# A change to a kernel

A Trainium2 kernel in raw Bass. Each change is traced through the code before it is run; then its result is given, and at the end why.

## The inputs

From the reference program:

~~~python
kernel_name = 'mk_perceiver_d2_seqx_r8_82b5a5'
~~~

The reference program's inputs, by name, type and shape:

~~~text
x: float32 [2, 128, 128]
ctx_1024: float32 [2, 2048, 128]
fside_BxSxS2_0: float32 [2, 128, 2048]
mask_1xSxS2_if1: int32 [1, 128, 2048]
mask_BxSxS2_ik1: int32 [2, 128, 2048]
L0_xattn_Wq: float32 [128, 128]
L0_xattn_bq: float32 [128]
L0_xattn_Wk: float32 [128, 128]
L0_xattn_bk: float32 [128]
L0_xattn_Wv: float32 [128, 128]
L0_xattn_bv: float32 [128]
L0_xattn_Wo: float32 [128, 128]
L0_xattn_bo: float32 [128]
L0_attn_W_write: float32 [128, 128]
L0_attn_W_read: float32 [128, 128]
L0_attn_decay: float32 []
L0_attn_log_alpha: float32 []
L0_ffn_w_gate: float32 [8, 128]
L0_ffn_w_fc: float32 [8, 64, 128]
L0_ffn_w_proj: float32 [8, 128, 64]
L1_xattn_wq_k: float32 [128, 128]
L1_xattn_wq_b: float32 [128]
L1_xattn_wk_k: float32 [128, 128]
L1_xattn_wk_b: float32 [128]
L1_xattn_wv_k: float32 [128, 128]
L1_xattn_wv_b: float32 [128]
L1_xattn_wo_k: float32 [128, 128]
L1_xattn_wo_b: float32 [128]
L1_attn_W_qkv: float32 [384, 128]
L1_attn_b_qkv: float32 [384]
L1_ffn_norm_g: float32 [128]
L1_ffn_norm_b: float32 [128]
L1_ffn_slot_g: float32 [128]
L1_ffn_slot_b: float32 [128]
L1_ffn_scale: float32 [1]
L1_ffn_slot_embeds: float32 [16, 64, 128]
L1_ffn_Wg: float32 [16, 128, 256]
L1_ffn_bg: float32 [16, 256]
L1_ffn_Wu: float32 [16, 128, 256]
L1_ffn_bu: float32 [16, 256]
L1_ffn_Wd: float32 [16, 256, 128]
L1_ffn_bd: float32 [16, 128]
~~~

## The kernel

This version passes the check below. Parts that the changes do not touch are left out, as marked.

~~~python
from contextlib import ExitStack
import concourse.bass as bass
from concourse import mybir
ALU = mybir.AluOpType
ACT = mybir.ActivationFunctionType
AX_X = mybir.AxisListType.X
F32 = mybir.dt.float32
BF16 = mybir.dt.bfloat16
I32 = mybir.dt.int32
B, N, D, T = 2, 128, 128, 2048
C = T // 128
HALF = T // 2
HEADS, DH = 16, 8
PARTS = 3
ROWS = PARTS * PARTS * DH
E0, I0 = 8, 64
E1, SLOTS, F1 = 16, 64, 256
NS = E1 * SLOTS
PAIRS = E1 // 2
EPS = 1e-5
MASKED = 1e9
CAUSAL = 1e30
FAR = 3e38
ITEMS = B * HEADS
WARM_UP = 8
F0, F1, F2, F3, F4, F5 = 0,0,0,0,0,0
SE_ITEM = 18
RING = 4
S0_SCALE = float(D) ** -0.5
S1_SCALE = float(DH) ** -0.5
START = (("ident", 128), ("x", B * D))
FIRST = (("wq_t", 128), ("wk_t", 128), ("wv_t", 128), ("wo", 128), ("bo_rows", 128),
         ("bq", 1), ("bk", 1), ("bv", 1), ("decay", 1), ("log_alpha", 1), ("wk1_b", 1))
SECOND = (("wk1", 128), ("wv1", 128), ("steps", 128), ("causal", 128), ("ww_t", 128), ("wr_t", 128),
          ("wgate_t", E0), ("lower", E0 * E0), ("wfc_t", E0 * I0), ("wproj_t", E0 * I0))
THIRD = (("wv1_b_rows", 128), ("wq1", 128), ("wo1", 128), ("wo1_b_rows", 128), ("wqkv_t", 384), ("bv_rows", 128), ("future", 128),
         ("select", 4 * DH), ("norm_g_rows", 128), ("norm_b_rows", 128), ("bg", 2 * E1), ("bu", 2 * E1),
         ("wq1_b", 1), ("bq_self", 1), ("bk_self", 1), ("norm_g", 1), ("norm_b", 1), ("slot_g", 1), ("slot_b", 1), ("scale", 1))
SIGNALS = """
start_in first_in second_in third_in ctxt_in0 ctxt_in1 ctxr_in mask0_in mask1_in0 mask1_in1 g_in0 g_in1 slots_in wg_in wu_in wd_in bd_in
ones_set dve_chain pool_chain mask0_ready spread_ready
var_ready rstd_ready xn_ready xnt_psum xnt_ready
fold_src fold_psum fold_ready qp_psum qp_ready row_psum xb_ready
mask1_ready s0_psum s0_masked s0_args s0_exp pt0_psum pt0_ready o0_psum o0_ready y0_psum x_ready
kp_psum kp_copied k_parts k_saved0 k_saved1 keys_in0 keys_in1 keys_in2 keys_in3 vp_psum v_copied v_ready
decay_exp decay_one decay_log v0_psum v0_ready st_psum sm_ready rd_psum rd_ready ro_psum
h0_psum rl_psum logits_max router_exp gates_ready gelu0_ready hw_ready ht_psum ht_ready f0_psum
q1_psum q_parts qr_psum queries_ready q_saved0 q_saved1 queries_in0 queries_in1
scores_psum scores_masked exp_ready pt_psum pt_copied pg_dve pg_pool pv_psum heads_copied heads_psum
at_ready att_psum att_ready wo_psum
q2_psum k2_psum v2_psum q2_ready k2_ready v2_ready gain_ready cs_psum cs_masked cs_exp pst_psum pst_ready ys_psum
se_rstd se_ready se_psum set_ready xf_ready xft_ready
ln_psum ln_max combine_exp ls_psum ls_max dispatch_exp dispatch_ready dt_psum dt_dve dt_act ct_psum ct_dve ct_act
sl_psum slots_ready g_psum u_psum gate_ready hmid_ready eo_psum eo_ready y_psum out_ready out_saved
""".split()
def columns(packed, names):
    views, at = {}, 0
    for name, n in names:
        views[name] = packed[:, at:at + n]
        at += n
    return views
def build(nc, a, out, k_dram, q_dram):
    with ExitStack() as ctx:
        def sb(name, shape, dt=F32):
            return ctx.enter_context(nc.sbuf_tensor(name, shape, dt))
        s = {name: ctx.enter_context(nc.semaphore(name)) for name in SIGNALS}
        keys_in = [s[f"keys_in{i}"] for i in range(RING)]
        start = sb("start", [128, sum(n for _, n in START)])
        first = sb("first", [128, sum(n for _, n in FIRST)])
        second = sb("second", [128, T])
        third = sb("third", [128, sum(n for _, n in THIRD)])
        w = {**columns(start, START), **columns(first, FIRST), **columns(second, SECOND), **columns(third, THIRD)}
        ident = w["ident"]
        ones = sb("ones", [128, 128])
        minus_half = sb("minus_half", [128, 8])
        ctx_t = sb("ctx_t", [128, B, T])
        ctx_r = sb("ctx_r", [128, B, C, D])
        g_t = sb("g_t", [128, B, C, N])
        mask1 = sb("mask1", [128, B, T])
        k_parts = sb("k_parts", [128, PARTS, B, T], BF16)
        keys = sb("keys", [ROWS, RING, T], BF16)
        queries = sb("queries", [ROWS, B, HEADS, N], BF16)
        v = sb("v", [128, B, C, D])
        lg = sb("lg", [128, 2, T])
        pg = sb("pg", [128, 2, T])
        pc = sb("pc", [128, 2, 512])
        se_t = sb("se_t", [128, NS])
        ring = [lg[:, 0, :], lg[:, 1, :], second[:, :]]
        mask0 = g_t[:, 1].rearrange("p c n -> p (c n)")
        k_full = [pc[:, :, :].rearrange("p a n -> p (a n)"), se_t[:, :]]
        se = se_t[:, :].rearrange("p (k d) -> p k d", d=D)
        spread = sb("spread", [128, 4, 5 * PARTS * DH], BF16)
        wg = ctx_t[:, :, :].rearrange("p b t -> p (b t)").rearrange("p (e f) -> p e f", e=E1)
        wu = ctx_r[:, :, :, :].rearrange("p b c d -> p (b c d)").rearrange("p (e f) -> p e f", e=E1)
        kw = k_parts[:, :, :, :].rearrange("p a b t -> p (a b t)").bitcast(F32)
        wd = kw[:, 0:E1 * 2 * D].rearrange("p (e k o) -> p e k o", e=E1, k=2)
        bd = kw[:, E1 * 2 * D:E1 * 2 * D + PAIRS * D].rearrange("p (k o) -> p k o", k=PAIRS)
        x = [w["x"].rearrange("p (b d) -> p b d", b=B)] + [sb(f"x{i}", [128, B, D])[:, :, :] for i in range(1, 6)]
        xb = sb("xb", [128, B, D])
        xn = sb("xn", [128, B, D])
        xnt = sb("xnt", [128, B, N + 2])
        stats = sb("stats", [128, 8, 6])
        mv = sb("mv", [128, 8, 2])
        ve = sb("ve", [128, 8])
        rstd = sb("rstd", [128, 8])
        folds = sb("folds", [128, 388])
        wob = sb("wob", [128, 128])
        t0 = sb("t0", [128, B * N])
        t1 = sb("t1", [128, B * N])
        t2 = sb("t2", [128, B * N])
        q_split = sb("q_split", [128, PARTS, B * N], BF16)
        heads_sb = sb("heads_sb", [128, 256])
        cols = sb("cols", [128, 96])
        m0 = cols[:, 0:4]
        flag, nflag, bias0, m0c, den0, rinv0 = (cols[:, 4 + 2 * i:6 + 2 * i] for i in range(6))
        rowc = cols[:, 16:18]
        bqbk = cols[:, 18:19]
        alpha, lgam, e1col = cols[:, 19:20], cols[:, 20:21], cols[:, 21:22]
        m2, den2, rinv2 = cols[:, 22:24], cols[:, 24:26], cols[:, 26:28]
        m_c, den_c, rinv_c = cols[:, 28:30], cols[:, 30:32], cols[:, 32:34]
        sg, sbias = cols[:, 34:35], cols[:, 35:36]
        scratch = cols[:, 78:79]
        mn = cols[:, 72:78]
        d_max, d_sum = cols[:, 40:56], cols[:, 56:72]
        den1 = sb("den1", [128, ITEMS])
        rinv1 = sb("rinv1", [128, ITEMS])
        router = sb("router", [128, 8, B * E0])
        versus = sb("versus", [128, 3, B * E0 * E0])
        ps = ctx.enter_context(nc.psum_tensor("ps", [128, 8, 512], F32))
        def wide(slot):
            return ps[:, 2 * slot:2 * slot + 2, :].rearrange("p a n -> p (a n)")
        combine = lg[:, 0, :].rearrange("p (b k n) -> p b k n", b=B, k=PAIRS)
        combine_t = lg[:, 1, :].rearrange("p (b k n) -> p b k n", b=B, k=PAIRS)
        dispatch_t = pg[:, 0, :].rearrange("p (k n) -> p k n", k=16)
        dispatch = pg[:, 1, :].rearrange("p (b n) -> p b n", b=B)
        slots_t = mask1[:, 0, :].rearrange("p (e b n) -> p e b n", e=E1, b=B)
        hmid = mask1[:, 1, 0:1024].rearrange("p (s k n) -> p s k n", s=4, k=2)
        eo = mask1[:, 1, 1024:1536].rearrange("p (s b n) -> p s b n", s=2, b=B)
        gate_h = mask1[:, 1, 1536:2048].rearrange("p (s k n) -> p s k n", s=2, k=2)
        hid = lg[:, 0, 0:1024]
        hid_t = lg[:, 1, 0:1024].rearrange("p (b k n) -> p b k n", b=B, k=4)
        def dispatch_group(g):
            return dispatch.rearrange("p b (k n) -> p k b n", n=128)[:, 2 * g:2 * g + 2]
        def bank_group(g):
            return ps[:, 4 + g, :].rearrange("p (k b n) -> p k b n", k=2, b=B)
        def xt(b):
            return xnt[:, b, 1:N + 1]
        xt2 = xnt[:, :, 1:N + 1]
        block = ctx.enter_context(nc.Block())
        @block.sync
        def _(sp):
            sp.dma_start(start[:, :], a["start"]).then_inc(s["start_in"], 16)
            sp.dma_start(first[:, :], a["first"]).then_inc(s["first_in"], 16)
            sp.dma_start(ctx_t[:, 0, :], a["ctx_t"][:, 0, :]).then_inc(s["ctxt_in0"], 16)
            sp.dma_start(mask0.bitcast(I32), a["mask0"]).then_inc(s["mask0_in"], 16)
            sp.dma_start(ctx_t[:, 1, :], a["ctx_t"][:, 1, :]).then_inc(s["ctxt_in1"], 16)
            sp.dma_start(second[:, 0:sum(n for _, n in SECOND)], a["second"]).then_inc(s["second_in"], 16)
            sp.dma_start(ctx_r[:, :, :, :], a["ctx_r"]).then_inc(s["ctxr_in"], 16)
            sp.dma_start(third[:, :], a["third"]).then_inc(s["third_in"], 16)
            def load_mask(b):
                sp.dma_start(mask1[:, b, :].bitcast(I32), a["mask1"][:, b, :]).then_inc(s[f"mask1_in{b}"], 16)
            def load_group(b):
                sp.dma_start(g_t[:, b], a["g_t"][:, b]).then_inc(s[f"g_in{b}"], 16)
            def save_keys(b):
                sp.wait_ge(s["k_parts"], 2 * b + 2)
                for p in range(PARTS):
                    sp.dma_start(k_dram[b, :, p], k_parts[:, p, b, :]).then_inc(s[f"k_saved{b}"], 16)
            def load_keys(i):
                b, h = i // HEADS, i % HEADS
                if i >= RING:
                    sp.wait_ge(s["scores_psum"], 2 * (i - RING) + 2)
                sp.dma_start(keys[:, i % RING, :], k_dram[b, h].rearrange("p d t -> (p d) t").unsqueeze(0)
                             .to_broadcast([PARTS, PARTS * DH, T])).then_inc(keys_in[i % RING], 16)
            load_mask(0)
            load_group(0)
            load_mask(1)
            sp.wait_ge(s["s0_masked"], 4)
            load_group(1)
            save_keys(0)
            sp.wait_ge(s["k_saved0"], 16 * PARTS)
            for i in range(RING):
                load_keys(i)
            save_keys(1)
            def save_queries(b):
                for r in range(PARTS):
                    sp.dma_start(q_dram[r, b].rearrange("d h n -> h d n"), q_split[:, r, b * N:(b + 1) * N])                      .then_inc(s[f"q_saved{b}"], 16)
            def load_queries(b, heads, signal):
                sp.wait_ge(s[f"q_saved{b}"], 16 * PARTS)
                for r in range(PARTS):
                    sp.dma_start(queries[PARTS * DH * r:PARTS * DH * (r + 1), b, heads, :].rearrange("r h n -> r (h n)"),
                                 q_dram[r, b][:, heads].rearrange("d h n -> d (h n)").unsqueeze(0)
                                 .to_broadcast([PARTS, DH, (heads.stop - heads.start) * N])).then_inc(signal, 16)
            sp.wait_ge(s["q_parts"], PARTS)
            save_queries(0)
            load_queries(0, slice(HEADS // 2, HEADS), s["queries_in0"])
            save_queries(1)
            sp.wait_ge(s["k_saved1"], 16 * PARTS)
            sp.wait_ge(s["vp_psum"], 4)
            sp.wait_ge(s["o0_psum"], 2)
            half_e = [slice(0, E1 // 2), slice(E1 // 2, E1)]
            extra = [(se, a["slots"], "slots_in")]
            extra += [(wg[:, h], a["wg"][:, h], "wg_in") for h in half_e]
            extra += [(wu[:, h], a["wu"][:, h], "wu_in") for h in half_e]
            extra += [(wd[:, h], a["wd"][:, h], "wd_in") for h in half_e]
            extra += [(bd, a["bd"], "bd_in")]
            for i in range(RING, ITEMS):
                load_keys(i)
                if i == RING:
                    load_queries(1, slice(0, HEADS), s["queries_in1"])
                if i % 3 == 0 and i // 3 - 2 < len(extra):
                    to, frm, signal = extra[i // 3 - 2]
                    sp.dma_start(to, frm).then_inc(s[signal], 16)
            sp.wait_ge(s["out_ready"], 2)
            sp.dma_start(out.rearrange("b n d -> n b d"), x[4]).then_inc(s["out_saved"], 16)
            sp.wait_ge(s["out_saved"], 16)
        @block.gpsimd
        def _(pool):
            chain = [0]
            def link(ins):
                chain[0] += 1
                ins.then_inc(s["pool_chain"], 1)
                pool.wait_ge(s["pool_chain"], chain[0])
            def inverse_root(k, n=B):
                pool.wait_ge(s["var_ready"], k + 1)
                pool.tensor_tensor(rstd[:, 0:n], ve[:, 0:n], minus_half[:, 0:n], ALU.pow).then_inc(s["rstd_ready"], 1)
            link(pool.memset(minus_half[:, :], -0.5))
# ... lines 227 to 232 left out
            def split(kb):
                b, half = kb // 2, kb % 2
                part = [k_parts[:, p, b, half * HALF:(half + 1) * HALF] for p in range(PARTS)]
                rest = k_full[kb % 2]
                pool.wait_ge(s["kp_copied"], kb + 1)
                link(pool.tensor_tensor(rest, rest, part[0], ALU.subtract))
                link(pool.tensor_scalar(part[1], rest, 1.0, 0.0, ALU.mult, ALU.add))
                pool.tensor_tensor(part[2], rest, part[1], ALU.subtract).then_inc(s["k_parts"], 1)
            def widen_mask(b):
                pool.wait_ge(s[f"mask1_in{b}"], 16)
                pool.tensor_scalar(mask1[:, b, :], mask1[:, b, :].bitcast(I32), -MASKED, MASKED, ALU.mult, ALU.add)\
                    .then_inc(s["mask1_ready"], 1)
            def bias_values(vb):
                b, half = vb // 2, vb % 2
                pool.wait_ge(s["v_copied"], vb + 1)
                rows = v[:, b, half * 8:half * 8 + 8, :]
                pool.tensor_tensor(rows, rows, w["wv1_b_rows"].unsqueeze(1).to_broadcast([128, 8, D]), ALU.add)\
                    .then_inc(s["v_ready"], 1)
# ... lines 251 to 296 left out
            def copy_keys(kb):
                b, half = kb // 2, kb % 2
                act.wait_ge(s["kp_psum"], kb + 1)
                if kb >= 2:
                    act.wait_ge(s["k_parts"], kb - 1)
                act.activation(k_full[kb % 2], wide(kb % 2), ACT.Identity, bias=w["wk1_b"])
                act.activation(k_parts[:, 0, b, half * HALF:(half + 1) * HALF], wide(kb % 2), ACT.Identity,
                               bias=w["wk1_b"]).then_inc(s["kp_copied"], 1)
            def copy_values(vb):
                b, half = vb // 2, vb % 2
                act.wait_ge(s["vp_psum"], vb + 1)
                act.activation(v[:, b, half * 8:half * 8 + 8, :].rearrange("p c d -> p (c d)"), wide(vb % 2), ACT.Copy)\
                   .then_inc(s["v_copied"], 1)
# ... lines 310 to 319 left out
            def copy_queries(g):
                act.wait_ge(s["qr_psum"], g + 1)
                act.activation(queries[:, 0, 4 * g:4 * g + 4, :].rearrange("r h n -> r (h n)"), ps[0:ROWS, 4 + g, :],
                               ACT.Copy).then_inc(s["queries_ready"], 1)
            copy_queries(0)
            copy_queries(1)
            def exponentials(i):
                act.wait_ge(s["scores_masked"], 2 * i + 2)
                act.activation(ring[i % 3], ring[i % 3], ACT.Exp, bias=mn[:, 2 * (i % 3) + 1:2 * (i % 3) + 2],
                               scale=-1.0, accum_out=den1[:, i:i + 1]).then_inc(s["exp_ready"], 1)
            def copy_quarter(i, n):
                act.wait_ge(s["pt_psum"], 4 * i + 2 * n + 2)
                if i > 0:
                    act.wait_ge(s["pg_pool"], 2 * (i - 1) + n + 1)
                act.activation(pc[:, n, :], ps[:, 7 if n else 5, :], ACT.Copy).then_inc(s["pt_copied"], 1)
            def copy_heads(g):
                act.wait_ge(s["pv_psum"], 2 * g + 2)
                if g:
                    act.wait_ge(s["heads_psum"], g)
                act.activation(heads_sb[:, :], ps[:, 6, 0:256], ACT.Copy).then_inc(s["heads_copied"], 1)
# ... lines 340 to 371 left out
            def gate(e):
                act.wait_ge(s["g_psum"], e + 1)
                if e >= 2:
                    act.wait_ge(s["hmid_ready"], 2 * (e - 1))
                for k in range(2):
                    act.activation(gate_h[:, e % 2, k, :], ps[:, 4 + e % 2, k * 128:(k + 1) * 128], ACT.Gelu,
                                   bias=w["bg"][:, 2 * e + k:2 * e + k + 1]).then_inc(s["gate_ready"], 1)
# ... lines 379 to 387 left out
            def link(ins):
                chain[0] += 1
                ins.then_inc(s["dve_chain"], 1)
                dve.wait_ge(s["dve_chain"], chain[0])
            def step(ins):
                chain[0] += 1
                ins.then_inc(s["dve_chain"], 1)
# ... lines 395 to 409 left out
            def keep_transpose(k):
                dve.wait_ge(s["xnt_psum"], k + 1)
                dve.tensor_copy(xt2, ps[:, 6, 0:256].rearrange("p (b n) -> p b n", b=B)).then_inc(s["xnt_ready"], 1)
            dve.wait_ge(s["start_in"], 16)
            def fold_sources():
                dve.wait_ge(s["first_in"], 16)
                dve.tensor_tensor(t2[:, 0:1], w["bq"], w["bk"], ALU.mult).then_inc(s["fold_src"], 1)
                dve.tensor_scalar(wob[:, :], w["wo"], w["bv"], None, ALU.mult).then_inc(s["fold_src"], 1)
# ... lines 418 to 457 left out
            def end_cross_attention(b):
                dve.wait_ge(s["y0_psum"], b + 1)
                link(dve.scalar_tensor_tensor(out=x[1][:, b, :], in0=ps[:, 7, b * N:(b + 1) * N],
                                              scalar=rinv0[:, b:b + 1], in1=xb[:, b, :], op0=ALU.mult, op1=ALU.add))
# ... lines 462 to 465 left out
            def zero_future():
                dve.wait_ge(s["decay_log"], 2)
                link(dve.tensor_tensor(w["steps"], w["steps"], w["causal"], ALU.mult))
# ... lines 469 to 485 left out
            def by_batch(t):
                return t.rearrange("p (b e) -> p b e", b=B)
            def over_rest(t):
                return t.unsqueeze(2).to_broadcast([128, B, E0])
# ... lines 490 to 517 left out
            def next_bias():
                dve.tensor_tensor(sg, w["slot_g"], w["scale"], ALU.mult).then_inc(s["gain_ready"], 1)
                dve.tensor_tensor(sbias, w["slot_b"], w["scale"], ALU.mult).then_inc(s["gain_ready"], 1)
# ... lines 521 to 544 left out
            def by_group(i, n):
                q = 2 * n
                if i % HEADS == 0:
                    dve.wait_ge(s[f"g_in{i // HEADS}"], 16)
                dve.wait_ge(s["pt_psum"], 4 * i + q + 1)
                if n == 0 and i >= 2:
                    dve.wait_ge(s["pv_psum"], i - 1)
                g = g_t[:, i // HEADS].rearrange("p c n -> p (c n)")[:, q * 512:(q + 1) * 512]
                dve.tensor_tensor(pg[:, i % 2, q * 512:(q + 1) * 512], ps[:, 4, :], g, ALU.mult)\
                   .then_inc(s["pg_dve"], 1)
# ... lines 555 to 620 left out
            def scale_dispatch(g):
                dve.wait_ge(s["dispatch_exp"], g + 1)
                group = slice(4 * g, 4 * g + 4)
                link(dve.reciprocal(d_sum[:, group], d_sum[:, group]))
                dve.tensor_tensor(dispatch_t[:, group, :], dispatch_t[:, group, :],
                                  d_sum[:, group].unsqueeze(2).to_broadcast([128, 4, N]), ALU.mult)\
                   .then_inc(s["dispatch_ready"], 1)
            def keep_dispatch(g):
                dve.wait_ge(s["dt_psum"], g + 1)
                dve.tensor_copy(dispatch_group(g), bank_group(g)).then_inc(s["dt_dve"], 1)
            def combine_maximum(b):
                dve.wait_ge(s["ln_psum"], b + 1)
                dve.tensor_reduce(m_c[:, b:b + 1], wide(b), AX_X, ALU.max, negate=True).then_inc(s["ln_max"], 1)
# ... lines 634 to 648 left out
            def by_gate(e):
                dve.wait_ge(s["u_psum"], e + 1)
                if e >= 4:
                    dve.wait_ge(s["eo_psum"], e // 2 - 1)
                for k in range(2):
                    dve.wait_ge(s["gate_ready"], 2 * e + k + 1)
                    dve.scalar_tensor_tensor(out=hmid[:, e % 4, k, :], in0=ps[:, 6 + e % 2, k * 128:(k + 1) * 128],
                                             scalar=w["bu"][:, 2 * e + k:2 * e + k + 1], in1=gate_h[:, e % 2, k, :],
                                             op0=ALU.add, op1=ALU.mult).then_inc(s["hmid_ready"], 1)
            def add_down_bias(p):
                dve.wait_ge(s["eo_psum"], p + 1)
                if p >= 2:
                    dve.wait_ge(s["y_psum"], p - 1)
                dve.tensor_tensor(eo[:, p % 2], ps[:, 2 + p % 2, 0:256].rearrange("p (b n) -> p b n", b=B),
                                  bd[:, p, :].unsqueeze(1).to_broadcast([128, B, D]), ALU.add).then_inc(s["eo_ready"], 1)
# ... lines 664 to 677 left out
        def _(pe):
            mm, tp = pe.matmul, pe.transpose
            def transpose_rows(k, ready, src=xn):
                for b in range(B):
                    pe.wait_ge(s["xn_ready"], ready + b + 1)
                    ins = tp(ps[:, 6, b * N:(b + 1) * N], src[:, b, :], ident)
                ins.then_inc(s["xnt_psum"], 1)
            def keep_busy(n, bank):
                for _ in range(n):
                    mm(ps[:, bank, 0:128], ones[:, :], ones[:, :], start=True, stop=True)
            pe.wait_ge(s["ones_set"], 1)
            keep_busy(WARM_UP, 0)
            pe.wait_ge(s["first_in"], 16)
            mm(ps[:, 7, 0:128], w["wq_t"], w["wk_t"], start=True, stop=True)
# ... lines 692 to 696 left out
            mm(ps[:, 7, 386:387], ones[:, :], t2[:, 0:1], start=True, stop=True).then_inc(s["fold_psum"], 1)
            keep_busy(F0, 0)
            transpose_rows(0, 0)
            keep_busy(F1, 0)
            pe.wait_ge(s["fold_ready"], 1)
            pe.wait_ge(s["xnt_ready"], 1)
# ... lines 703 to 705 left out
            ins.then_inc(s["row_psum"], 1)
            keep_busy(F2, 0)
            pe.wait_ge(s["qp_ready"], 1)
            for b in range(B):
# ... lines 710 to 717 left out
            def project_keys(kb):
                b, half = kb // 2, kb % 2
                if kb < 2:
                    pe.wait_ge(s["s0_masked"], 3 + kb)
                else:
                    pe.wait_ge(s["kp_copied"], kb - 1)
                for n in range(2):
                    ins = mm(ps[:, 2 * half + n, :], w["wk1"],
                             ctx_t[:, b, half * HALF + n * 512:half * HALF + (n + 1) * 512], start=True, stop=True)
                ins.then_inc(s["kp_psum"], 1)
            def project_values(vb):
                b, half = vb // 2, vb % 2
                if vb < 2:
                    pe.wait_ge(s["kp_copied"], 3 + vb)
                else:
                    pe.wait_ge(s["v_copied"], vb - 1)
                for c in range(8):
                    t = (half * 8 + c) * 128
                    ins = mm(ps[:, 2 * half + c // 4, (c % 4) * 128:(c % 4 + 1) * 128], ctx_t[:, b, t:t + 128], w["wv1"],
                             start=True, stop=True)
                ins.then_inc(s["vp_psum"], 1)
            def transpose_first(b, q):
                t = 4 * b + q
                if q == 0:
                    pe.wait_ge(s["s0_exp"], b + 1)
                if t >= 2:
                    pe.wait_ge(s["pt0_ready"], t - 1)
                for n in range(4):
                    c = 4 * q + n
                    ins = tp(ps[:, 4 + t % 2, n * 128:(n + 1) * 128], lg[:, b, c * 128:(c + 1) * 128], ident)
                ins.then_inc(s["pt0_psum"], 1)
            def weigh_context(b, q):
                if b and q == 0:
                    pe.wait_ge(s["o0_ready"], 1)
                pe.wait_ge(s["pt0_ready"], 4 * b + q + 1)
                for c in range(4 * q, 4 * q + 4):
                    ins = mm(ps[:, 6, b * N:(b + 1) * N], ctx_r[:, b, c, :], pg[:, b, c * 128:(c + 1) * 128],
                             start=(c == 0), stop=(c == C - 1))
                if q == 3:
                    ins.then_inc(s["o0_psum"], 1)
            def project_context(b):
                pe.wait_ge(s["o0_ready"], b + 1)
                mm(ps[:, 7, b * N:(b + 1) * N], t1[:, b * N:(b + 1) * N], folds[:, 128:256], start=True, stop=True)\
                    .then_inc(s["y0_psum"], 1)
            pe.wait_ge(s["second_in"], 16)
            project_keys(0)
            for q in range(4):
                transpose_first(0, q)
            pe.wait_ge(s["ctxr_in"], 16)
            for q in range(4):
                weigh_context(0, q)
                transpose_first(1, q)
            project_context(0)
            for q in range(4):
                weigh_context(1, q)
            project_keys(1)
            project_context(1)
            project_keys(2)
            transpose_rows(1, 2)
            pe.wait_ge(s["xnt_ready"], 2)
            for b in range(B):
                ins = mm(ps[:, 7, b * N:(b + 1) * N], xt(b), w["ww_t"], start=True, stop=True)
            ins.then_inc(s["v0_psum"], 1)
            for b in range(B):
                ins = mm(ps[:, 4, b * N:(b + 1) * N], xnt[:, b, 0:N], xt(b), start=True, stop=True)
            ins.then_inc(s["st_psum"], 1)
            pe.wait_ge(s["v0_ready"], 1)
            pe.wait_ge(s["sm_ready"], 1)
            for b in range(B):
                ins = mm(ps[:, 5, b * N:(b + 1) * N], t0[:, b * N:(b + 1) * N], t1[:, b * N:(b + 1) * N], start=True, stop=True)
            ins.then_inc(s["rd_psum"], 1)
            pe.wait_ge(s["rd_ready"], 1)
            for b in range(B):
                ins = mm(ps[:, 6, b * N:(b + 1) * N], t2[:, b * N:(b + 1) * N], w["wr_t"], start=True, stop=True)
            ins.then_inc(s["ro_psum"], 1)
            project_keys(3)
            transpose_rows(2, 4)
            pe.wait_ge(s["xnt_ready"], 3)
            for b in range(B):
                ins = mm(ps[:, 7, b * E0:(b + 1) * E0], xt(b), w["wgate_t"], start=True, stop=True)
            ins.then_inc(s["rl_psum"], 1)
            for b in range(B):
                ins = mm(ps[:, 4 + b, :], xt(b), w["wfc_t"], start=True, stop=True)
            ins.then_inc(s["h0_psum"], 1)
            project_values(0)
            project_values(1)
            pe.wait_ge(s["hw_ready"], 1)
            for b in range(B):
                for k in range(4):
                    at = b * 512 + k * 128
                    ins = tp(ps[:, 6 + b, k * 128:(k + 1) * 128], lg[:, 0, at:at + 128], ident)
                ins.then_inc(s["ht_psum"], 1)
            for b in range(B):
                pe.wait_ge(s["ht_ready"], b + 1)
                for k in range(4):
                    ins = mm(ps[:, 4, b * N:(b + 1) * N], hid_t[:, b, k, :], w["wproj_t"][:, k * 128:(k + 1) * 128],
                             start=(k == 0), stop=(k == 3))
            ins.then_inc(s["f0_psum"], 1)
            project_values(2)
            transpose_rows(3, 6)
            pe.wait_ge(s["xnt_ready"], 4)
            pe.wait_ge(s["third_in"], 16)
            mm(ps[:, 5, 0:256], w["wq1"], xt2, start=True, stop=True).then_inc(s["q1_psum"], 1)
            project_values(3)
            def spread_queries(g):
                rows = slice(32 * g, 32 * g + 32)
                for j in range(4):
                    for r in range(PARTS):
                        if g == 0 and j == 0:
                            pe.wait_ge(s["q_parts"], r + 1)
                        at = (PARTS - 1 - r) * PARTS * DH
                        ins = mm(ps[0:ROWS, 4 + g, j * N:(j + 1) * N], spread[rows, j, at:at + ROWS],
                                 q_split[rows, r, 0:N], start=(r == 0), stop=(r == PARTS - 1))
                ins.then_inc(s["qr_psum"], 1)
            def scores(i, half):
                b, h = i // HEADS, i % HEADS
                if half == 0:
                    pe.wait_ge(keys_in[i % RING], 16 * (i // RING + 1))
                    if i == 0:
                        pe.wait_ge(s["queries_ready"], 1)
                    if i == 4:
                        pe.wait_ge(s["queries_ready"], 2)
                    if i == HEADS // 2:
                        pe.wait_ge(s["queries_in0"], 16 * PARTS)
                    if i == HEADS:
                        pe.wait_ge(s["queries_in1"], 16 * PARTS)
                if i >= 1:
                    pe.wait_ge(s["scores_masked"], 2 * i + half - 1)
                for n in range(2):
                    at = half * HALF + n * 512
                    ins = mm(ps[:, 2 * half + n, :], queries[:, b, h, :], keys[:, i % RING, at:at + 512],
                             start=True, stop=True)
                ins.then_inc(s["scores_psum"], 1)
            def transpose_quarter(i, q):
                bank = (4, 5, 4, 7)[q]
                if q == 0:
                    pe.wait_ge(s["exp_ready"], i + 1)
                if bank == 4 and (i or q):
                    pe.wait_ge(s["pg_dve"], 2 * i + q // 2)
                elif bank != 4 and i:
                    pe.wait_ge(s["pt_copied"], 2 * (i - 1) + q // 2 + 1)
                for n in range(4):
                    c = 4 * q + n
                    ins = tp(ps[:, bank, n * 128:(n + 1) * 128], ring[i % 3][:, c * 128:(c + 1) * 128], ident)
                ins.then_inc(s["pt_psum"], 1)
            def weigh_values(i, n):
                b, h = i // HEADS, i % HEADS
                if n == 0 and i % HEADS == 0:
                    pe.wait_ge(s["v_ready"], 2 * b + 2)
                if n == 0 and i % 2 == 0 and i:
                    pe.wait_ge(s["heads_copied"], i // 2)
                for q in range(2 * n, 2 * n + 2):
                    pe.wait_ge(s["pg_pool" if q % 2 else "pg_dve"], 2 * i + q // 2 + 1)
                    for j in range(4):
                        c = 4 * q + j
                        ins = mm(ps[32 * j:32 * j + 32, 6, (h % 2) * 128:(h % 2 + 1) * 128],
                                 v[:, b, c, 32 * (h // 4):32 * (h // 4) + 32], pg[:, i % 2, c * 128:(c + 1) * 128],
                                 start=(q == 0), stop=(q == 3))
                if n:
                    ins.then_inc(s["pv_psum"], 1)
            def gather_heads(g):
                pe.wait_ge(s["heads_copied"], g + 1)
                for n in range(2):
                    i = 2 * g + n
                    ins = mm(ps[:, 6, 256 + i * DH:256 + (i + 1) * DH], heads_sb[:, n * 128:(n + 1) * 128],
                             w["select"][:, (i % 4) * DH:(i % 4 + 1) * DH], start=True, stop=True)
                ins.then_inc(s["heads_psum"], 1)
            pe.wait_ge(s["spread_ready"], 1)
            spread_queries(0)
            pe.wait_ge(s["v_copied"], 4)
            scores(0, 0)
            scores(0, 1)
            spread_queries(1)
            scores(1, 0)
            scores(1, 1)
            transpose_quarter(0, 0)
            pe.wait_ge(s["queries_ready"], 2)
            transpose_quarter(0, 1)
            scores(2, 0)
            transpose_quarter(0, 2)
            transpose_quarter(0, 3)
            scores(2, 1)
            scores(3, 0)
            scores(3, 1)
            for i in range(1, ITEMS):
                transpose_quarter(i, 0)
                transpose_quarter(i, 1)
                weigh_values(i - 1, 0)
                if i + 3 < ITEMS:
                    scores(i + 3, 0)
                transpose_quarter(i, 2)
                transpose_quarter(i, 3)
                weigh_values(i - 1, 1)
                if i + 3 < ITEMS:
                    scores(i + 3, 1)
                if i % 2 and i >= 3:
                    gather_heads((i - 3) // 2)
            for n in range(2):
                weigh_values(ITEMS - 1, n)
            gather_heads(ITEMS // 2 - 1)
            pe.wait_ge(s["se_ready"], 8)
            for k in range(8):
                ins = tp(ps[:, k // 4, (k % 4) * 128:(k % 4 + 1) * 128], se[:, k, :], ident)
            ins.then_inc(s["se_psum"], 1)
            pe.wait_ge(s["at_ready"], 1)
            for b in range(B):
                ins = tp(ps[:, 4, b * N:(b + 1) * N], t0[:, b * N:(b + 1) * N], ident)
            ins.then_inc(s["att_psum"], 1)
            pe.wait_ge(s["att_ready"], 1)
            for b in range(B):
                ins = mm(ps[:, 5, b * N:(b + 1) * N], t1[:, b * N:(b + 1) * N], w["wo1"], start=True, stop=True)
            ins.then_inc(s["wo_psum"], 1)
            keep_busy(F3, 0)
            transpose_rows(4, 8)
            pe.wait_ge(s["xnt_ready"], 5)
            mm(ps[:, 7, 0:256], w["wqkv_t"][:, 0:128], xt2, start=True, stop=True).then_inc(s["q2_psum"], 1)
            mm(ps[:, 5, 0:256], w["wqkv_t"][:, 128:256], xt2, start=True, stop=True).then_inc(s["k2_psum"], 1)
            pe.wait_ge(s["q2_ready"], 1)
            pe.wait_ge(s["k2_ready"], 1)
            for b in range(B):
                ins = mm(ps[:, 4, b * N:(b + 1) * N], t0[:, b * N:(b + 1) * N], t1[:, b * N:(b + 1) * N], start=True, stop=True)
            ins.then_inc(s["cs_psum"], 1)
            for b in range(B):
                ins = mm(ps[:, 3, b * N:(b + 1) * N], xt(b), w["wqkv_t"][:, 256:384], start=True, stop=True)
            ins.then_inc(s["v2_psum"], 1)
            keep_busy(F4, 0)
            for b in range(B):
                pe.wait_ge(s["cs_exp"], b + 1)
                ins = tp(ps[:, 5, b * N:(b + 1) * N], lg[:, 0, b * N:(b + 1) * N], ident)
            ins.then_inc(s["pst_psum"], 1)
            pe.wait_ge(s["pst_ready"], 1)
            pe.wait_ge(s["v2_ready"], 1)
            for b in range(B):
                ins = mm(ps[:, 6, b * N:(b + 1) * N], t1[:, b * N:(b + 1) * N], t2[:, b * N:(b + 1) * N], start=True, stop=True)
            ins.then_inc(s["ys_psum"], 1)
            keep_busy(F5, 0)
            transpose_rows(5, 10)
            pe.wait_ge(s["xft_ready"], 1)
            pe.wait_ge(s["set_ready"], 1)
            for k in range(8):
                ins = mm(ps[:, 4 + k // 2, (k % 2) * 256:(k % 2 + 1) * 256], se_t[:, k * 128:(k + 1) * 128], t0[:, :],
                         start=True, stop=True)
                if k % 2:
                    ins.then_inc(s["ls_psum"], 1)
            def combine_logits(b):
                for n in range(2):
                    ins = mm(ps[:, 2 * b + n, :], t0[:, b * N:(b + 1) * N], se_t[:, n * 512:(n + 1) * 512], start=True, stop=True)
                ins.then_inc(s["ln_psum"], 1)
            def transpose_dispatch(g):
                pe.wait_ge(s["dispatch_ready"], g + 1)
                for t in range(4):
                    ins = tp(ps[:, 4 + g, t * 128:(t + 1) * 128], dispatch_t[:, 4 * g + t, :], ident)
                ins.then_inc(s["dt_psum"], 1)
            def fill_slots(n):
                for b in range(B):
                    ins = mm(ps[:, 4 + 2 * n + b, :], xb[:, b, :], dispatch[:, b, n * 512:(n + 1) * 512], start=True, stop=True)
                ins.then_inc(s["sl_psum"], 1)
            def up_gate(e):
                if e >= 2:
                    pe.wait_ge(s["gate_ready"], 2 * (e - 1))
                for k in range(2):
                    ins = mm(ps[:, 4 + e % 2, k * 128:(k + 1) * 128], wg[:, e, k * 128:(k + 1) * 128], slots_t[:, e, :, :],
                             start=True, stop=True)
                ins.then_inc(s["g_psum"], 1)
            def up_linear(e):
                if e >= 2:
                    pe.wait_ge(s["hmid_ready"], 2 * (e - 1))
                for k in range(2):
                    ins = mm(ps[:, 6 + e % 2, k * 128:(k + 1) * 128], wu[:, e, k * 128:(k + 1) * 128], slots_t[:, e, :, :],
                             start=True, stop=True)
                ins.then_inc(s["u_psum"], 1)
            def up(e):
                up_gate(e)
                up_linear(e)
            def down(p):
                if p >= 2:
                    pe.wait_ge(s["eo_ready"], p - 1)
                pe.wait_ge(s["hmid_ready"], 4 * p + 4)
                for b in range(B):
                    for k in range(2):
                        for j in range(2):
                            e = 2 * p + j
                            ins = mm(ps[64 * j:64 * j + 64, 2 + p % 2, b * N:(b + 1) * N],
                                     hmid[:, e % 4, k, b * SLOTS:(b + 1) * SLOTS], wd[:, e, k, :], start=(k == 0), stop=(k == 1))
                ins.then_inc(s["eo_psum"], 1)
            def back(p):
                pe.wait_ge(s["eo_ready"], p + 1)
                for b in range(B):
                    ins = mm(ps[:, b, 0:128], combine_t[:, b, p, :], eo[:, p % 2, b, :], start=(p == 0), stop=(p == PAIRS - 1))
                ins.then_inc(s["y_psum"], 1)
            combine_logits(0)
            transpose_dispatch(0)
            transpose_dispatch(1)
            combine_logits(1)
            transpose_dispatch(2)
            pe.wait_ge(s["xf_ready"], 1)
            pe.wait_ge(s["dt_dve"], 2)
            fill_slots(0)
            transpose_dispatch(3)
            pe.wait_ge(s["dt_act"], 2)
            fill_slots(1)
            for name in ("wg_in", "wu_in", "wd_in"):
                pe.wait_ge(s[name], 32)
            pe.wait_ge(s["slots_ready"], 1)
            up_gate(0)
            up_gate(1)
            pe.wait_ge(s["slots_ready"], 2)
            up_linear(0)
            up_linear(1)
            pe.wait_ge(s["combine_exp"], 2)
            for b in range(B):
                for k in range(PAIRS):
                    ins = tp(ps[:, 2 * b + k // 4, (k % 4) * 128:(k % 4 + 1) * 128], combine[:, b, k, :], ident)
                ins.then_inc(s["ct_psum"], 1)
            up(2)
            pe.wait_ge(s["ct_dve"], 1)
            pe.wait_ge(s["ct_act"], 1)
            down(0)
            up(3)
            for p in range(1, PAIRS):
                if p + 1 < PAIRS:
                    up(2 * p + 2)
                down(p)
                back(p - 1)
                if p + 1 < PAIRS:
                    up(2 * p + 3)
            back(PAIRS - 1)
def kernel(**inputs):
    import numpy as np
    import concourse.bacc as bacc
    from concourse.bass_utils import run_bass_kernel_spmd as run
    i = {name: np.asarray(value) for name, value in inputs.items()}
    def rows(vector):
        return np.broadcast_to(vector.reshape(1, -1), (128, vector.size))
    def col(vector):
        return vector.reshape(128, 1)
    f = np.float32
    j, p = np.arange(N)[:, None], np.arange(N)[None, :]
    e, o = np.arange(E0)[:, None], np.arange(E0)[None, :]
    select = np.zeros((128, 4, DH), f)
    for n in range(4):
        for g in range(4):
            for d in range(DH):
                select[32 * g + DH * n + d, n, d] = 1
    qkv_b = i["L1_attn_b_qkv"]
    parts = {
        "ident": np.eye(128, dtype=f), "x": i["x"].transpose(1, 0, 2).reshape(N, B * D),
        "wq_t": i["L0_xattn_Wq"].T, "wk_t": i["L0_xattn_Wk"].T, "wv_t": i["L0_xattn_Wv"].T, "wo": i["L0_xattn_Wo"],
        "bo_rows": rows(i["L0_xattn_bo"]), "bq": col(i["L0_xattn_bq"]), "bk": col(i["L0_xattn_bk"]),
        "bv": col(i["L0_xattn_bv"]), "decay": rows(i["L0_attn_decay"]), "log_alpha": rows(i["L0_attn_log_alpha"]),
        "wk1": i["L1_xattn_wk_k"], "wk1_b": col(i["L1_xattn_wk_b"]), "wv1": i["L1_xattn_wv_k"],
        "wv1_b_rows": rows(i["L1_xattn_wv_b"]),
        "steps": np.maximum(p - 1 - j, 0).astype(f), "causal": (p > j).astype(f),
        "ww_t": i["L0_attn_W_write"].T, "wr_t": i["L0_attn_W_read"].T,
        "wgate_t": i["L0_ffn_w_gate"].T, "lower": rows((o < e).astype(f).reshape(-1)),
        "wfc_t": i["L0_ffn_w_fc"].reshape(E0 * I0, D).T,
        "wproj_t": i["L0_ffn_w_proj"].transpose(0, 2, 1).reshape(4, 128, D).transpose(1, 0, 2).reshape(128, 4 * D),
        "wq1": i["L1_xattn_wq_k"], "wo1": i["L1_xattn_wo_k"], "wo1_b_rows": rows(i["L1_xattn_wo_b"]),
        "wqkv_t": i["L1_attn_W_qkv"].T, "bv_rows": rows(qkv_b[256:384]),
        "future": np.where(p > j, f(CAUSAL), f(0)).astype(f), "select": select.reshape(128, 4 * DH),
        "norm_g_rows": rows(i["L1_ffn_norm_g"]), "norm_b_rows": rows(i["L1_ffn_norm_b"]),
        "bg": i["L1_ffn_bg"].reshape(2 * E1, 128).T, "bu": i["L1_ffn_bu"].reshape(2 * E1, 128).T,
        "wq1_b": col(i["L1_xattn_wq_b"]), "bq_self": col(qkv_b[0:128]), "bk_self": col(qkv_b[128:256]),
        "norm_g": col(i["L1_ffn_norm_g"]), "norm_b": col(i["L1_ffn_norm_b"]), "slot_g": col(i["L1_ffn_slot_g"]),
        "slot_b": col(i["L1_ffn_slot_b"]), "scale": rows(i["L1_ffn_scale"]),
    }
    c = i["ctx_1024"]
    arrays = {
        "start": np.concatenate([parts[n] for n, _ in START], axis=1),
        "first": np.concatenate([parts[n] for n, _ in FIRST], axis=1),
        "second": np.concatenate([parts[n] for n, _ in SECOND], axis=1),
        "third": np.concatenate([parts[n] for n, _ in THIRD], axis=1),
        "ctx_t": c.transpose(2, 0, 1), "ctx_r": c.reshape(B, C, 128, D).transpose(2, 0, 1, 3),
        "g_t": i["fside_BxSxS2_0"].reshape(B, N, C, 128).transpose(3, 0, 2, 1),
        "mask0": i["mask_1xSxS2_if1"][0], "mask1": i["mask_BxSxS2_ik1"].transpose(1, 0, 2),
        "slots": i["L1_ffn_slot_embeds"].reshape(8, 128, D).transpose(1, 0, 2),
        "wg": i["L1_ffn_Wg"].transpose(1, 0, 2), "wu": i["L1_ffn_Wu"].transpose(1, 0, 2),
        "wd": i["L1_ffn_Wd"].reshape(E1, 2, 128, D).transpose(2, 0, 1, 3),
        "bd": np.broadcast_to(i["L1_ffn_bd"].reshape(PAIRS, 2, 1, D).transpose(1, 2, 0, 3), (2, SLOTS, PAIRS, D))
              .reshape(128, PAIRS, D),
    }
    nc = bacc.Bacc("TRN2", target_bir_lowering=False, num_devices=1)
    feeds, aps = {}, {}
    for name, array in arrays.items():
        feeds[f"in_{name}"] = array = np.ascontiguousarray(array)
        aps[name] = nc.dram_tensor(f"in_{name}", array.shape, mybir.dt.from_np(array.dtype), kind="ExternalInput").ap()
    out = nc.dram_tensor("out_0", (B, N, D), F32, kind="ExternalOutput").ap()
    q_dram = nc.dram_tensor("q_dram", (PARTS, B, DH, HEADS, N), BF16, kind="Internal").ap()
    k_dram = nc.dram_tensor("k_dram", (B, HEADS, PARTS, DH, T), BF16, kind="Internal").ap()
    build(nc, aps, out, k_dram, q_dram)
    r = run(nc, [feeds], core_ids=[0])
    return r.results[0]["out_0"]
~~~

## The check

Each version is built for the chip and then run in the instruction-level simulator with its race detector on. The run must end, and the outputs must be finite and agree with the reference within bounds. A version can fail by a data race, a semaphore race, a deadlock, NaN or inf, wrong values, a read of memory that it has not written, or a refusal by the build. The simulator fills memory that was never written with NaN and refuses most reads of bytes that still belong to an earlier tile.

## Change 1, to the kernel above

~~~diff
--- before.py
+++ after.py
@@ -22,8 +22,8 @@
 CAUSAL = 1e30
 FAR = 3e38
 ITEMS = B * HEADS
-WARM_UP = 8
-F0, F1, F2, F3, F4, F5 = 0,0,0,0,0,0
+WARM_UP = 10
+F0, F1, F2, F3, F4, F5 = 2,2,2,8,0,10
 SE_ITEM = 18
 RING = 4
 S0_SCALE = float(D) ** -0.5
@@ -927,7 +927,7 @@
             for b in range(B):
                 ins = mm(ps[:, 5, b * N:(b + 1) * N], t1[:, b * N:(b + 1) * N], w["wo1"], start=True, stop=True)
             ins.then_inc(s["wo_psum"], 1)
-            keep_busy(F3, 0)
+            keep_busy(F3, 2)
             transpose_rows(4, 8)
             pe.wait_ge(s["xnt_ready"], 5)
             mm(ps[:, 7, 0:256], w["wqkv_t"][:, 0:128], xt2, start=True, stop=True).then_inc(s["q2_psum"], 1)
@@ -940,7 +940,7 @@
             for b in range(B):
                 ins = mm(ps[:, 3, b * N:(b + 1) * N], xt(b), w["wqkv_t"][:, 256:384], start=True, stop=True)
             ins.then_inc(s["v2_psum"], 1)
-            keep_busy(F4, 0)
+            keep_busy(F4, 2)
             for b in range(B):
                 pe.wait_ge(s["cs_exp"], b + 1)
                 ins = tp(ps[:, 5, b * N:(b + 1) * N], lg[:, 0, b * N:(b + 1) * N], ident)
@@ -950,7 +950,7 @@
             for b in range(B):
                 ins = mm(ps[:, 6, b * N:(b + 1) * N], t1[:, b * N:(b + 1) * N], t2[:, b * N:(b + 1) * N], start=True, stop=True)
             ins.then_inc(s["ys_psum"], 1)
-            keep_busy(F5, 0)
+            keep_busy(F5, 2)
             transpose_rows(5, 10)
             pe.wait_ge(s["xft_ready"], 1)
             pe.wait_ge(s["set_ready"], 1)
~~~

### Trace

1. The hunks in order.
   - Constants: `WARM_UP` 8→10; `F0..F5` from zeros to 2,2,2,8,0,10. `keep_busy` on bank 0 now runs at F0, F1 and F2.
   - `keep_busy(F3, 0)`→`keep_busy(F3, 2)`: 8 matmuls into bank 2, columns 0:128, after `wo_psum`.
   - `keep_busy(F4, 0)`→bank 2, with count 0.
   - `keep_busy(F5, 0)`→bank 2: 10 matmuls after `ys_psum`.
   No semaphore or wait is altered.

2. Names. `F1` is first bound in `E1, SLOTS, F1 = 16, 64, 256`, then rebound by the F0..F5 line. Could a shape depend on it? The passing version already had F1 equal to 0, and the printed shapes use literals such as `k * 128`; the only printed use is `keep_busy(F1, 0)`. Going 0→2 only alters that count.

3. Operands of the added matmuls: `mm(ps[:, bank, 0:128], ones[:, :], ones[:, :], start=True, stop=True)`. Shapes are 128x128 fp32 from SBUF into 512 bytes of one 2 KiB bank, which is legal. `ones` is its own `sb` buffer, and PE waits `ones_set` >= 1 before the first warm-up. No alias view is printed over `ones`, and the later matmul to `ps[:, 7, 386:387]` reads it too. The loop attaches no `then_inc`, so no count moves.

4. Do added matmuls steal an increment? `ins` inside `keep_busy` does not exist; each caller has already run `ins.then_inc(...)` before the call: `fold_psum` before F0, `xnt_psum` inside `transpose_rows` before F1, `row_psum` before F2. The chain is intact.

5. Warm-up: trips 0, 5 and 9 write bank 0 columns 0:128 before anything else on PE. Nothing is signalled from bank 0 before this, so no reader is released. PE matmuls start and complete in program order, and these all use the full array, so no row-tile conflict arises.

6. F0 and F1, bank 0. Who could be reading bank 0? The printed fold results sit in bank 7 (`ps[:, 7, 0:128]`, column 386) and the transposes in bank 6 (`ps[:, 6, b * N:...]`, read by `keep_transpose`). Bank 0 has no printed reader here. Lines 692-696 are left out, between two bank 7 writes; their bank is not guessed.

7. F2, bank 0, runs after `row_psum` and before `pe.wait_ge(s["qp_ready"], 1)`. Could the query-projection result live in bank 0 while its copy is pending? Lines 703-705, which would name the bank, are left out. The first cross-attention scores come after the `qp_ready` wait, so their data is not yet there to be cleared. The printed lines show no conflict, but this place is not fully closed.

8. F3, bank 2. With bank 0 retained, eight matmuls would meet the slot-embedding transposes: `tp(ps[:, k // 4, ...], se[:, k, :], ident)` fills banks 0 and 1, released by `se_psum`, and PE waits `set_ready` only after F5. Bank 2 is outside k//4 = 0..1. Previous bank 2 content: `scores(31, 1)` writes banks 2 and 3. Its reader signals `scores_masked`; `exponentials(31)` waits 2*31+2 = 64 and then raises `exp_ready` to 32; `transpose_quarter(31, 0)` waits `exp_ready` >= 32. That PE wait precedes F3, so the DVE reads of bank 2 are finished. Part of mask_scores is left out, but the printed protocol already lets `scores(i+1)` overwrite on this same count.

9. F3's other neighbours: the attention output is in bank 4, `wo` in bank 5, the next transposes in bank 6. A clear of written-bits in bank 2 touches only bank 2, per the Trainium skill's PSUM page, and no accumulation is open there.

10. F4: `range(0)` emits nothing. Its `v2` neighbour writes bank 3, which bank 2 would not overlap anyway.

11. F5: trips 0..9 write bank 2 after `ys_psum` on bank 6. Possible concurrent readers: `ys` bank 6; `v2` in bank 3 was closed by the `v2_ready` wait. Next bank 2 write is `combine_logits(1)`, `ps[:, 2 * b + n, :]` with b=1, n=0: `start=True` overwrites columns 0:512, in PE order. Readers are released by `ln_psum` after that, so the junk of value 128 is never read. `down(0)` likewise starts bank 2 afresh with `start=(k == 0)`.

12. Hang check: the added work waits on nothing and signals nothing; PE only reaches later waits later. Values stay finite at 128.

13. Weighing: the riskiest new access is F3's write of bank 2, closed by `pe.wait_ge(s["exp_ready"], i + 1)` at i=31 together with the 64 on `scores_masked`. What remains is the unseen bank of the query projection beside F2. No printed line leads to a fault, so the forecast is that the version passes.

Verdict before the run: it passes the check (chance of passing: 90 in 100).

### Result

The version passed the check.

## Why change 1 passed

A near version failed with a data race:

~~~text
PsumBankConflict: PSUM bank conflict (core 0): PE WRITE(ps) and the earlier Activation READ(ps) both use PSUM bank 0, partitions 0-31, and nothing orders them: the earlier instruction is Activation instruction #136 and engine PE is only synchronized with Activation instructions through #135.
Prior Instruction I-733 : ACT Activation wait:S[gain_ready]>=2 out=[dt.float32@se_t_set:[[1024, 128], [1, 1024]]] in=[dt.float32@ps_set:[[4096, 128], [1, 1024]], dt.float32@cols_set+35:[[96, 128], [1, 1]], dt.float32@cols_set+34:[[96, 128], [1, 1]], 0] func=ActivationFunctionType.Identity  update:S[set_ready]++1
[cut]
~~~

From that version to this one:

~~~diff
--- before.py
+++ after.py
@@ -23,6 +23,6 @@
 FAR = 3e38
 ITEMS = B * HEADS
-WARM_UP = 8
-F0, F1, F2, F3, F4, F5 = 0,0,0,8,2,10
+WARM_UP = 10
+F0, F1, F2, F3, F4, F5 = 2,2,2,8,0,10
 SE_ITEM = 18
 RING = 4
@@ -928,5 +928,5 @@
                 ins = mm(ps[:, 5, b * N:(b + 1) * N], t1[:, b * N:(b + 1) * N], w["wo1"], start=True, stop=True)
             ins.then_inc(s["wo_psum"], 1)
-            keep_busy(F3, 0)
+            keep_busy(F3, 2)
             transpose_rows(4, 8)
             pe.wait_ge(s["xnt_ready"], 5)
@@ -941,5 +941,5 @@
                 ins = mm(ps[:, 3, b * N:(b + 1) * N], xt(b), w["wqkv_t"][:, 256:384], start=True, stop=True)
             ins.then_inc(s["v2_psum"], 1)
-            keep_busy(F4, 0)
+            keep_busy(F4, 2)
             for b in range(B):
                 pe.wait_ge(s["cs_exp"], b + 1)
@@ -951,5 +951,5 @@
                 ins = mm(ps[:, 6, b * N:(b + 1) * N], t1[:, b * N:(b + 1) * N], t2[:, b * N:(b + 1) * N], start=True, stop=True)
             ins.then_inc(s["ys_psum"], 1)
-            keep_busy(F5, 0)
+            keep_busy(F5, 2)
             transpose_rows(5, 10)
             pe.wait_ge(s["xft_ready"], 1)
~~~

The easiest place to break was the stretch from `se_psum` to `pe.wait_ge(s["set_ready"], 1)`. Before F3, PE transposes the slot embeddings into banks 0 and 1 through `tp(ps[:, k // 4, ...], se[:, k, :], ident)`. An Activation instruction later reads 1024 floats of `ps` into `se_t` and raises `set_ready`; PE waits for it only after F5. Banks 0 and 1 are therefore live across F3.

`keep_busy(F3, 2)` and `keep_busy(F5, 2)` stay out of them, and F4 is 0. Bank 2 is free: the `scores_masked` count of 64 precedes `exp_ready` 32, which PE awaits in `transpose_quarter(31, 0)`. `combine_logits(1)` later rewrites it with `start=True`.

The near version ran 8, 2 and 10 matmuls into bank 0 there. Its message names the `set_ready` Activation reading bank 0, with PE synchronized only through #135. Which of the three calls made the PE write is not printed; it is likely one of them. An F3 write could also destroy transposed embeddings before the read.

The deciding rule, in the message and the Trainium skill's PSUM page, is that a PE write and an Activation read of one bank and quadrant need an order.

On a chip. No chip run of this version is shown, and a pass in the simulator leaves that open.

The trace in hindsight. The forecast was right. Step 8 decided it, with step 11: the slot embeddings occupy banks 0 and 1, `set_ready` is awaited only after F5, and bank 2 was released by the 64 on `scores_masked` and `exp_ready` 32. The counts of 8 and 10 matmuls, the banks 2 and 3 of `scores(31, 1)` and the value 128 recount correctly. Steps 6 and 7 met left-out lines (692 to 696 and 703 to 705) and said so; step 8 leaned in part on the left-out mask_scores. The pass settles for the simulator that F0, F1 and F2 in bank 0 conflict with nothing, the doubt that step 7 left open.

To carry over. When filler matmuls are added or enabled between a PE result and the PE wait on its reader's signal, check that their PSUM bank is none of the banks still awaiting that reader, even if their output is never used.
